# Start-up of the first chunk: tile-by-tile x loads, LayerNorm and PE turn, half-chunk high/low split, k0 and scale loads on the ACT queue, first half of w0 built on ScalarE

A Trainium2 kernel in raw Bass, reviewed for correctness before it was run.

## The reference

~~~python
import numpy as np
import jax
import jax.numpy as jnp
def _softmax(x, axis=-1):
    return jax.nn.softmax(x, axis=axis)
def _gelu(x):
    return jax.nn.gelu(x, approximate=True)
def _silu(x):
    return jax.nn.silu(x)
def _sigmoid(x):
    return jax.nn.sigmoid(x)
def _layernorm(x, axis=-1, eps=1e-05):
    m = jnp.mean(x, axis=axis, keepdims=True)
    v = jnp.var(x, axis=axis, keepdims=True)
    return (x - m) / jnp.sqrt(v + eps)
def _scatter_add(tgt, idx, src, axis=0):
    return tgt.at[idx].add(src)
def _segment_sum(src, seg, n):
    return jax.ops.segment_sum(src, seg, n)
kernel_name = 'mk_macaron_d1_jaxref_r4_8e966c'
def setup_inputs(seed: int=0):
    np.random.seed(seed)
    _w = jnp.asarray
    def _L0_attn_setup():
        import jax, jax.numpy as jnp
        import numpy as np
        B, S, D, H = (4, 512, 256, 16)
        DK = D // H
        key = jax.random.key(seed)
        ks = jax.random.split(key, 5)
        scale = 1.0 / np.sqrt(D)
        x = jax.random.normal(ks[0], (B, S, D), dtype=jnp.float32)
        w_q = jax.random.normal(ks[1], (D, D), dtype=jnp.float32) * scale
        w_k = jax.random.normal(ks[2], (D, D), dtype=jnp.float32) * scale
        w_v = jax.random.normal(ks[3], (D, D), dtype=jnp.float32) * scale
        w_o = jax.random.normal(ks[4], (D, D), dtype=jnp.float32) * scale
        b_o = jnp.zeros((D,), dtype=jnp.float32)
        return {'x': x, 'w_q': w_q, 'w_k': w_k, 'w_v': w_v, 'w_o': w_o, 'b_o': b_o}
    _L0_attn_in = _L0_attn_setup()
    def _L0_ffn_setup():
        import jax, jax.numpy as jnp
        import numpy as np
        import math
        D_IN = 256
        FEATURES = (1024, 1024, 256)
        BATCH, SEQ = (8, 512)
        def _conn_dense(kernel_bool, x):
            w = jnp.where(kernel_bool, jnp.float32(1.0), jnp.float32(-1.0))
            return x @ w
        key = jax.random.key(seed)
        kx, kk0, kk1, kk2 = jax.random.split(key, 4)
        x = jax.random.normal(kx, (BATCH, SEQ, D_IN), dtype=jnp.float32)
        k0 = jax.random.randint(kk0, (2 * D_IN, FEATURES[0]), 0, 2).astype(jnp.bool_)
        k1 = jax.random.randint(kk1, (FEATURES[0], FEATURES[1]), 0, 2).astype(jnp.bool_)
        k2 = jax.random.randint(kk2, (FEATURES[1], FEATURES[2]), 0, 2).astype(jnp.bool_)
        s0 = jnp.asarray(1.0 / math.sqrt(2 * D_IN), dtype=jnp.float32)
        s1 = jnp.asarray(1.0 / math.sqrt(FEATURES[0]), dtype=jnp.float32)
        s2 = jnp.asarray(1.0 / math.sqrt(FEATURES[1]), dtype=jnp.float32)
        return {'x': x, 'k0': k0, 'k1': k1, 'k2': k2, 's0': s0, 's1': s1, 's2': s2}
    _L0_ffn_in = _L0_ffn_setup()
    _d = {'L0_attn_x': _L0_attn_in['x'], 'L0_attn_w_q': _L0_attn_in['w_q'], 'L0_attn_w_k': _L0_attn_in['w_k'], 'L0_attn_w_v': _L0_attn_in['w_v'], 'L0_attn_w_o': _L0_attn_in['w_o'], 'L0_attn_b_o': _L0_attn_in['b_o'], 'L0_ffn_k0': _L0_ffn_in['k0'], 'L0_ffn_k1': _L0_ffn_in['k1'], 'L0_ffn_k2': _L0_ffn_in['k2'], 'L0_ffn_s0': _L0_ffn_in['s0'], 'L0_ffn_s1': _L0_ffn_in['s1'], 'L0_ffn_s2': _L0_ffn_in['s2']}
    _x0 = _d['L0_attn_x']
    _d['L0_attn_x'] = jax.random.normal(jax.random.fold_in(jax.random.key(seed), 1), (2, 2048, 256), dtype=_x0.dtype)
    del _x0
    return _d
def reference(L0_attn_x, L0_attn_w_q, L0_attn_w_k, L0_attn_w_v, L0_attn_w_o, L0_attn_b_o, L0_ffn_k0, L0_ffn_k1, L0_ffn_k2, L0_ffn_s0, L0_ffn_s1, L0_ffn_s2):
    def _L0_attn_ref(x, w_q, w_k, w_v, w_o, b_o):
        import jax, jax.numpy as jnp
        import numpy as np
        B, S, D, H = (4, 512, 256, 16)
        DK = D // H
        b, s, d = x.shape
        q = (x @ w_q.T).reshape(b, s, H, DK).transpose(0, 2, 1, 3)
        k = (x @ w_k.T).reshape(b, s, H, DK).transpose(0, 2, 1, 3)
        v = (x @ w_v.T).reshape(b, s, H, DK).transpose(0, 2, 1, 3)
        scores = jnp.einsum('bhqd,bhkd->bhqk', q, k) / jnp.sqrt(jnp.float32(DK))
        causal = jnp.triu(jnp.ones((s, s), dtype=bool), k=1)
        scores = jnp.where(causal[None, None], jnp.float32(-1000000000.0), scores)
        attn = jax.nn.softmax(scores, axis=-1)
        ctx = jnp.einsum('bhqk,bhkd->bhqd', attn, v)
        ctx = ctx.transpose(0, 2, 1, 3).reshape(b, s, d)
        return ctx @ w_o.T + b_o
    def _L0_ffn_ref(x, k0, k1, k2, s0, s1, s2):
        import jax, jax.numpy as jnp
        import numpy as np
        import math
        D_IN = 256
        FEATURES = (1024, 1024, 256)
        BATCH, SEQ = (8, 512)
        def _conn_dense(kernel_bool, x):
            w = jnp.where(kernel_bool, jnp.float32(1.0), jnp.float32(-1.0))
            return x @ w
        h = jnp.concatenate([x, -x], axis=-1)
        h = s0 * _conn_dense(k0, h)
        h = jax.nn.relu(h) * 2
        h = s1 * _conn_dense(k1, h)
        h = jax.nn.relu(h) * 2
        h = s2 * _conn_dense(k2, h)
        return h
    x = L0_attn_x
    x = x + 0.5 * _L0_ffn_ref(_layernorm(x, axis=-1), L0_ffn_k0, L0_ffn_k1, L0_ffn_k2, L0_ffn_s0, L0_ffn_s1, L0_ffn_s2)
    x = x + _L0_attn_ref(_layernorm(x, axis=-1), L0_attn_w_q, L0_attn_w_k, L0_attn_w_v, L0_attn_w_o, L0_attn_b_o)
    x = x + 0.5 * _L0_ffn_ref(_layernorm(x, axis=-1), L0_ffn_k0, L0_ffn_k1, L0_ffn_k2, L0_ffn_s0, L0_ffn_s1, L0_ffn_s2)
    return x
_drawn_inputs = setup_inputs
def setup_inputs(seed=0):
    import zlib
    import numpy as np
    out = dict(_drawn_inputs(seed))
    spreads = {'L0_attn_b_o': (0.0, 0.1)}
    factors = {}
    for name, (base, spread) in spreads.items():
        noise = np.random.default_rng([zlib.crc32(name.encode()), seed]).standard_normal(out[name].shape)
        drawn = base * np.exp(spread * noise) if base else spread * noise
        out[name] = jnp.asarray(drawn.astype(out[name].dtype))
    for name, factor in factors.items():
        out[name] = (out[name] * factor).astype(out[name].dtype)
    return out
~~~

## The kernel before

This version passed the check below.

Parts that the change does not touch are left out, as marked.

~~~python
from contextlib import ExitStack
import concourse.bass as bass
from concourse import mybir
F32 = mybir.dt.float32
F16 = mybir.dt.float16
U8 = mybir.dt.uint8
U32 = mybir.dt.uint32
ALU = mybir.AluOpType
ACT = mybir.ActivationFunctionType
AX = mybir.AxisListType
RMAX = bass.bass_isa.ReduceOp.max
P = 128
BATCH, SEQ, D = 2, 2048, 256
HEADS, DK = 16, 16
HID = 1024
TOK = BATCH * SEQ
CH = 512
NCH = TOK // CH
TPC = CH // P
DT = D // P
HT = HID // P
EPS = 1e-5
RSQRT_BITS = 0x5F3759DF
X_SCALE = 2.0 ** 8
W0_SCALE = 2.0 ** -4
W1_SCALE = 2.0 ** -8
FFN_UNSCALE = 1.0 / (X_SCALE * W0_SCALE * W1_SCALE)
QK_SCALE = 2.0 ** 3
M_SCALE = 2.0 ** 13
MASK_A, MASK_B = 2.0 ** 15, -60000.0
PAIRS = HEADS // 2
ALL_PAIRS = BATCH * PAIRS
QCH = SEQ // CH
QT = SEQ // P
STEPS = sum(2 * i + 2 for i in range(QCH))
UNITS = sum(TPC * (i + 1) for i in range(QCH))
LEAD = 24
S_USES = UNITS + QCH
ST_BANKS, P_SLOTS = 3, 4
PV_LAG = 3
PV_POINTS = (2, 2, 2, 3, 0, 0, 1, 3, 3, 3, 3, 1, 2, 0, 1, 0, 2, 2, 2, 0)
TURN_DELAY = (2, 7, 4, 3)
ITEM_POINTS = (8, 8, 18, 21, 24, 27, 27, 32, 36, 38, 46, 47, 52, 56, 60, 63, 66, 70, 77, 77, 79, 81, 81, 90,
# ... lines 44 to 57 left out
        self.t_ps = new("t_ps")
        self.xh = new("xh")
        self.xl = new("xl")
        self.x_turned = new("x_turned")
        self.l0_ps = new("l0_ps")
        self.l0_hi = new("l0_hi")
        self.l0_lo = new("l0_lo")
        self.l1_ps = new("l1_ps")
        self.l1_hi = new("l1_hi")
        self.l1_lo = new("l1_lo")
        self.l2_ps = new("l2_ps")
        self.res = new("res")
class PhaseASems:
    def __init__(self, new):
        self.x_in = new("x_in")
        self.k0_in = new("k0_in")
        self.k1_in = new("k1_in")
        self.k2_in = new("k2_in")
        self.w_in = new("w_in")
        self.s_in = new("s_in")
        self.bo_in = new("bo_in")
        self.zero = new("zero")
        self.consts = new("consts")
        self.pick = new("pick")
        self.vones = new("vones")
        self.sgn = new("sgn")
        self.sprep = new("sprep")
        self.w0d = new("w0d")
        self.w0 = new("w0")
        self.w0_right = new("w0_right")
        self.w1 = new("w1")
# ... lines 89 to 171 left out
def build(nc, x, w_q, w_k, w_v, w_o, b_o, k0, k1, k2, s0, s1, s2, out):
    x_chunks = x.rearrange("b (c t p) d -> (b c) p t d", t=TPC, p=P)
    out_chunks = out.rearrange("b (c t p) d -> (b c) p t d", t=TPC, p=P)
    qk_scr = nc.dram_tensor("qk_scr", (2, 2, BATCH * PAIRS * 2 * DK, SEQ), F16).ap()
    v_scr = nc.dram_tensor("v_scr", (BATCH * PAIRS, SEQ, 64), F32).ap()
    ctx_scr = nc.dram_tensor("ctx_scr", (BATCH * PAIRS, P, SEQ), F32).ap()
    with ExitStack() as top:
        def sbuf(stack, name, shape, dt):
            return stack.enter_context(nc.sbuf_tensor(name, shape, dt))
        def psum(stack, name, shape):
            return stack.enter_context(nc.psum_tensor(name, shape, F32))
        def sem(stack, prefix):
            return lambda name: stack.enter_context(nc.semaphore(prefix + name))
# ... lines 185 to 206 left out
        HEAD_ROWS = (slice(0, 64), slice(64, 128))
        SHIFT_ROWS = (slice(64, 66), slice(0, 2))
        ALL_ROWS = (slice(0, 66), slice(0, 128))
        def load_pair(sp, u, pair):
            for h in range(2):
                for g in range(4):
                    rows = slice(h * 64 + g * DK, h * 64 + (g + 1) * DK)
                    src = bass.ds(pair * 2 * DK + h * DK, DK)
                    sp.dma_start(q_part(u, h, rows, slice(0, SEQ)), qk_scr[g // 2, 0, src, :]).then_inc(qk_in[u], 16)
                    sp.dma_start(k_part(u, h, rows, slice(0, SEQ)), qk_scr[g % 2, 1, src, :]).then_inc(qk_in[u], 16)
            sp.dma_start(v_buf[u][:, :, :], v_scr[bass.ds(pair, 1)].rearrange("o (t p) e -> p (o t) e", p=P)).then_inc(v_in[u], 16)
        def k_part(u, h, rows, cols):
            return qk_buf[u][rows, h, cols]
        def q_part(u, h, rows, cols):
            return qk_buf[u][rows, 2 + h, cols]
        ffn_memory = {}
        def ffn_sbuf(n, shape, dt):
            if n not in ffn_memory:
                ffn_memory[n] = sbuf(top, "ffn_" + n, shape, dt)
            return ffn_memory[n]
        def ffn_psum(n, shape):
            if n not in ffn_memory:
                ffn_memory[n] = psum(top, "ffn_" + n, shape)
            return ffn_memory[n]
        def x_tile(c, t):
            return x_res[:, bass.ds(c * TPC + t, 1), :].rearrange("p o d -> p (o d)")
        def x_tiles(c, t, n):
            return x_res[:, bass.ds(c * TPC + t, n), :].rearrange("p o d -> p (o d)")
        def ln_buffers(name):
            return LayerNormBuffers(lambda n, shape, dt: sbuf(top, f"{name}_{n}", shape, dt), LayerNormSems(sem(top, name + "_")))
        def dve_ln_stats(ln, c):
            for t in range(TPC):
                nc.vector.bn_stats(ln.bn[:, t, :], x_tile(c, t)).then_inc(ln.sem.stat, 1)
            wait(nc.vector, ln.sem.stat, c * TPC + TPC)
            nc.vector.sem_inc(ln.sem.gate, 1)
            for t in range(TPC):
                nc.vector.bn_aggr(ln.mv[:, t, :], ln.bn[:, t, :]).then_inc(ln.sem.mv, 1)
            wait(nc.vector, ln.sem.mv, c * TPC + TPC)
            nc.vector.tensor_scalar(ln.ve[:, :], ln.mv[:, :, 1], EPS, None, ALU.add).then_inc(ln.sem.ve, 1)
        def act_ln_sqrt(ln, c):
            wait(nc.scalar, ln.sem.ve, c + 1)
            nc.scalar.activation(ln.sd[:, :], ln.ve[:, :], ACT.Sqrt).then_inc(ln.sem.sd, 1)
        def dve_root(ln):
            bits, guess = ln.nt[:, :].bitcast(U32), ln.sd[:, :].bitcast(U32)
            wait(nc.vector, ln.sem.ve, 1)
            nc.vector.tensor_scalar(bits, ln.ve[:, :].bitcast(U32), 1, None, ALU.logical_shift_right).then_inc(ln.sem.root, 1)
            wait(nc.vector, ln.sem.root, 1)
            nc.vector.tensor_scalar(guess, bits, -1.0, float(RSQRT_BITS), ALU.mult, ALU.add).then_inc(ln.sem.root, 1)
            for n in range(2):
                wait(nc.vector, ln.sem.root, 4 * n + 2)
                nc.vector.tensor_tensor(ln.nt[:, :], ln.sd[:, :], ln.sd[:, :], ALU.mult).then_inc(ln.sem.root, 1)
                wait(nc.vector, ln.sem.root, 4 * n + 3)
                nc.vector.tensor_tensor(ln.rs[:, :], ln.nt[:, :], ln.ve[:, :], ALU.mult).then_inc(ln.sem.root, 1)
                wait(nc.vector, ln.sem.root, 4 * n + 4)
                nc.vector.tensor_scalar(ln.nt[:, :], ln.rs[:, :], -0.5, 1.5, ALU.mult, ALU.add).then_inc(ln.sem.root, 1)
                wait(nc.vector, ln.sem.root, 4 * n + 5)
                nc.vector.tensor_tensor(ln.sd[:, :], ln.sd[:, :], ln.nt[:, :], ALU.mult).then_inc(ln.sem.root, 1)
            wait(nc.vector, ln.sem.root, 10)
        def dve_ln_finish(ln, c, xn_read, roots=1):
            if roots is None:
                dve_root(ln)
                nc.vector.tensor_copy(ln.rs[:, :], ln.sd[:, :]).then_inc(ln.sem.step, 1)
            else:
                wait(nc.vector, ln.sem.sd, c + roots)
                nc.vector.reciprocal(ln.rs[:, :], ln.sd[:, :]).then_inc(ln.sem.step, 1)
            wait(nc.vector, ln.sem.step, c * 4 + 1)
            nc.vector.tensor_tensor(ln.nt[:, :], ln.rs[:, :], ln.rs[:, :], ALU.mult).then_inc(ln.sem.step, 1)
            wait(nc.vector, ln.sem.step, c * 4 + 2)
            nc.vector.tensor_tensor(ln.sd[:, :], ln.nt[:, :], ln.ve[:, :], ALU.mult).then_inc(ln.sem.step, 1)
            wait(nc.vector, ln.sem.step, c * 4 + 3)
            nc.vector.tensor_scalar(ln.nt[:, :], ln.sd[:, :], -0.5, 1.5, ALU.mult, ALU.add).then_inc(ln.sem.step, 1)
            wait(nc.vector, ln.sem.step, c * 4 + 4)
            nc.vector.tensor_tensor(ln.rstd[:, :], ln.rs[:, :], ln.nt[:, :], ALU.mult).then_inc(ln.sem.rstd, 1)
            wait(nc.vector, ln.sem.rstd, c + 1)
            wait(nc.vector, xn_read, c)
            for t in range(TPC):
                ins = nc.vector.tensor_scalar(ln.xn[:, t, :], x_tile(c, t), ln.mv[:, t, 0:1], ln.rstd[:, t:t + 1],
                                              ALU.subtract, ALU.mult)
            ins.then_inc(ln.sem.xn, 1)
        def pe_transpose(ln, ps, done):
            for kt in range(DT):
                for t in range(TPC):
                    ins = nc.tensor.transpose(ps[:, kt, t * P:(t + 1) * P], ln.xn[:, t, kt * P:(kt + 1) * P], ident[:, :])
            ins.then_inc(done, 1)
        def ffn_buffers(name):
            return FfnBuffers(ffn_sbuf, ffn_psum, FfnSems(sem(top, name + "_")))
        def pe_l0(f, c, free, ms=range(HT)):
            if isinstance(c, int) and c == 0:
                wait(nc.tensor, f.sem.xl, 1)
            else:
                wait(nc.tensor, f.sem.x_turned, c * 64)
            for m in ms:
                free(m)
                for kt in range(DT):
                    for part in (f.xh, f.xl):
                        ins = nc.tensor.matmul(f.mm[:, m % 4, :], w0[:, kt, m * P:(m + 1) * P], part[:, kt, :],
                                               start=(kt == 0 and part is f.xh), stop=(kt == DT - 1 and part is f.xl))
                ins.then_inc(f.sem.l0_ps, 1)
        def pe_l1(f, c, ms, free, fill=None, rows=None, fills=()):
            for m in ms:
                free(m)
                for kt in range(HT):
                    if m == 0:
                        wait(nc.tensor, f.sem.l0_lo, c * HT + kt + 1)
                        if rows:
                            rows(kt)
# ... lines 313 to 315 left out
                    if kt == HT - 1:
                        ins.then_inc(f.sem.l1_ps, 1)
                    if fill and kt in fills[m]:
                        fill()
        def pe_l2(f, c, free, fill=None):
            for t in range(TPC):
                if t % 2 == 0:
                    free(t // 2)
                for kt in range(HT):
                    if t == 0:
                        wait(nc.tensor, f.sem.l1_lo, c * HT + kt + 1)
                    for part in (f.h2h, f.h2l):
                        ins = nc.tensor.matmul(f.acc[:, t // 2, t % 2 * D:(t % 2 + 1) * D], part[:, kt, t * P:(t + 1) * P],
                                               w2[:, kt, :], start=(kt == 0 and part is f.h2h),
                                               stop=(kt == HT - 1 and part is f.h2l))
                if t % 2 == 1:
                    ins.then_inc(f.sem.l2_ps, 1)
                if fill and t < TPC - 1:
                    fill()
        def act_x(f, c):
            wait(nc.scalar, f.sem.t_ps, c + 1)
            wait(nc.scalar, f.sem.l0_ps, c * HT)
            nc.scalar.activation(f.xh[:, :, :], f.tr[:, :, :], ACT.Copy, scale=X_SCALE).then_inc(f.sem.xh, 1)
        def dve_x(f, c):
            wait(nc.vector, f.sem.xh, c + 1)
            for kt in range(DT):
                ins = nc.vector.scalar_tensor_tensor(out=f.xl[:, kt, :], in0=f.tr[:, kt, :], scalar=X_SCALE,
                                                     in1=f.xh[:, kt, :], op0=ALU.mult, op1=ALU.subtract)
            ins.then_inc(f.sem.xl, 1)
        def act_x_rows(f, ln, c):
            wait(nc.scalar, ln.sem.xn, c + 1)
            wait(nc.scalar, f.sem.x_turned, (c - 1) * 64)
            nc.scalar.activation(f.xt[:, :, 0, :], ln.xn[:, :, :], ACT.Copy, scale=X_SCALE).then_inc(f.sem.xh, 1)
        def dve_x_rows(f, ln, c):
            wait(nc.vector, f.sem.xh, c + 1)
            nc.vector.scalar_tensor_tensor(out=f.xt[:, :, 1, :], in0=ln.xn[:, :, :], scalar=X_SCALE,
                                           in1=f.xt[:, :, 0, :], op0=ALU.mult, op1=ALU.subtract).then_inc(f.sem.xl, 1)
        def sp_turn_x(sp, f, c):
            wait(sp, f.sem.xl, c + 1)
            wait(sp, f.sem.l0_ps, c * HT)
            for t in range(TPC):
# ... lines 357 to 368 left out
        def dve_x_high(f, c):
            wait(nc.vector, f.sem.t_ps, c + 1)
            nc.vector.tensor_scalar(f.xh[:, :, :], f.tr[:, :, :], X_SCALE, None, ALU.mult).then_inc(f.sem.xh, 1)
        def dve_hidden(f, c, ms, layer):
            hi, lo, src, dst = ((f.sem.l0_hi, f.sem.l0_lo, f.h1h, f.h1l), (f.sem.l1_hi, f.sem.l1_lo, f.h2h, f.h2l))[layer]
            for m in ms:
                wait(nc.vector, hi, c * HT + m + 1)
                nc.vector.scalar_tensor_tensor(out=dst[:, m, :], in0=f.mm[:, m % 4, :], scalar=0.0, in1=src[:, m, :],
                                               op0=ALU.max, op1=ALU.subtract).then_inc(lo, 1)
        def dve_residual(f, c, js=range(2)):
            for j in js:
# ... lines 380 to 391 left out
        def load_ctx(sp, b, i, to=(ctx_in, wgt_in), done=sc.ctx_in, parts=range(2 * DT)):
            for a in range(2):
                for hf in range(DT):
# ... lines 395 to 398 left out
                    for dst, e in zip(to, (0, DK)):
                        sp.dma_start(dst[:, a, hf, :], src[:, e:e + DK, :]).then_inc(done, 16)
        def load_done(c):
            return c * 128
# ... lines 403 to 405 left out
        FIRST_PARTS = ((0, slice(0, 256)), (0, slice(256, CH)), (1, slice(0, CH)))
        def dve_first_inverse(kt, cols):
            wait(nc.vector, sc.wgt_sum, 1)
            nc.vector.reciprocal(wgt_first[:, 0, kt, cols], wgt_first[:, 0, kt, cols]).then_inc(sc.wgt_part, 1)
        def pe_out_proj(pe, c, free, ts=range(TPC)):
            wait(pe, sc.ctx_n, c + 1)
            for t in ts:
# ... lines 413 to 417 left out
                if t % 2 == 1:
                    ins.then_inc(sc.o_ps, 1)
        units = [("unit", t, r) for i in range(QCH) for t in range(TPC * i, TPC * i + TPC) for r in range(i + 1)]
        last_unit = {i: max(n for n, x in enumerate(units) if x[1] // TPC == i) for i in range(QCH)}
# ... lines 422 to 426 left out
        PERIOD = PERIOD[PERIOD.index((0, units[LEAD])):PERIOD.index((1, units[LEAD]))]
        AHEAD = [x for d, x in PERIOD if d == 1]
# ... lines 429 to 444 left out
        ALL_STEPS = ALL_PAIRS * STEPS
        OUT_PROJ_AT = {(STEPS - 7, 2): 0, (STEPS - 6, 0): 1, (STEPS - 6, 2): 2, (STEPS - 5, 0): 3}
        FIRST_SUM_PAIR, FIRST_SUM_STEP = ALL_PAIRS - 3, STEPS - 6
        FIRST_LOAD_PAIRS = range(PAIRS + 1, PAIRS + 5)
        TURN_STEP = STEPS - 2
        EXPS = 4 * STEPS
# ... lines 451 to 476 left out
        s_ps = (fa.tr, fa.acc)
        def pe_item(u, x, slot, done, cols):
            wait(nc.tensor, sb.s_done, done)
            if x[0] == "unit":
                _, t, r = x
# ... lines 482 to 493 left out
            else:
                wait(nc.tensor, sb.m_cols, cols)
                ins = nc.tensor.matmul(s_ps[slot][0:4 * TPC, 0, 0:P], m_col.rearrange("p h a t -> p (h a t)"), ident_h[:, :],
                                       start=True, stop=True)
            ins.then_inc(sb.s_ready, 1)
        def dve_item(u, x, use, slot, chunks):
            wait(nc.vector, sb.s_ready, use + 1)
# ... lines 501 to 513 left out
        def pool_columns(chunks):
# ... lines 515 to 519 left out
            wait(nc.gpsimd, sb.m_hi, chunks + 1)
            nc.gpsimd.tensor_tensor(m_col[:, :, 1, :], m_low[:, :, :], m_col[:, :, 0, :], ALU.subtract).then_inc(sb.m_cols, 1)
        def sp_rows(sp, u, i, use):
            wait(sp, sb.s_done, use + 1)
# ... lines 524 to 531 left out
        with ExitStack() as st:
# ... lines 533 to 555 left out
            def pe_t2(c, last=False):
                wait(nc.tensor, ln2.sem.xn, c + 1)
                if last:
                    wait(nc.tensor, sb.s_done, last_use(0, in_qk))
                pe_transpose(ln2, f.tr, se.t2_ps)
            def pe_qk(c, src, bank_free, fill=None):
                wait(nc.tensor, se.x2_t, c + 1)
                for j in range(2 * DT):
                    bank_free(j)
                    for kt in range(DT):
                        ins = nc.tensor.matmul(f.mm[:, j, :], w_t[:, j // DT, kt, j % DT * P:(j % DT + 1) * P],
                                               src[:, kt, :], start=(kt == 0), stop=(kt == DT - 1))
                    ins.then_inc(se.qk_ps, 1)
                    if fill:
                        fill()
            def pe_v(c, src, bank_free):
                for t in range(TPC):
# ... lines 573 to 577 left out
                    if t % 2 == 1:
                        ins.then_inc(se.v_ps, 1)
            def act_x2(c, dst):
                wait(nc.scalar, se.t2_ps, c + 1)
                if dst is proj_in:
                    wait(nc.scalar, se.v_ps, c * 2)
                nc.scalar.activation(dst[:, :, :], f.tr[:, :, :], ACT.Copy).then_inc(se.x2_t, 1)
            def act_qk(c, js):
                for j in js:
# ... lines 587 to 589 left out
                    nc.scalar.activation(qk_hi[:, j, :], f.mm[:, j, :], ACT.Copy,
                                         scale=qk_scale[:, j // DT:j // DT + 1]).then_inc(se.qk_hi, 1)
            def act_v(c):
                for j in range(2):
                    if j == 0:
                        wait(nc.scalar, se.v_st, c * 64)
                    wait(nc.scalar, se.v_ps, c * 2 + j + 1)
                    nc.scalar.activation(v_pad[:, 2 * j:2 * j + 2, :, 0:DK].rearrange("p t h d -> p (t h) d"),
                                         f.acc[:, j, :].rearrange("p (g d) -> p g d", d=DK),
                                         ACT.Copy).then_inc(se.v_ev, 1)
            proj_last = w_in[:, 0:DT, :, :].rearrange("p n t d -> p n (t d)")
            def dve_qk(c, js):
                for j in js:
                    wait(nc.vector, se.qk_hi, c * 4 + j + 1)
                    nc.vector.scalar_tensor_tensor(out=qk_lo[:, j, :], in0=f.mm[:, j, :],
                                                   scalar=qk_scale[:, j // DT:j // DT + 1], in1=qk_hi[:, j, :],
                                                   op0=ALU.mult, op1=ALU.subtract).then_inc(se.qk_lo, 1)
            @block.sync
            def _(sp):
                sp.dma_start(x_res[:, 0:TPC, :], x_chunks[0]).then_inc(se.x_in, 16)
                for n, s in enumerate((s0, s1, s2)):
                    sp.dma_start(s_in[:, n:n + 1], s.rearrange("(a b) -> a b", a=1).to_broadcast([P, 1])).then_inc(se.s_in, 16)
                sp.dma_start(k0_u8[:, :, :], k0.rearrange("(t p) f -> p t f", p=P)).then_inc(se.k0_in, 16)
                sp.dma_start(k1_u8[:, :, :], k1.rearrange("(t p) f -> p t f", p=P)).then_inc(se.k1_in, 16)
                for n, w in enumerate((w_q, w_k, w_v, w_o)):
                    sp.dma_start(w_in[:, n, :, :], w.rearrange("(t p) d -> p t d", p=P)).then_inc(se.w_in, 16)
                sp.dma_start(k2_u8[:, :, :], k2.rearrange("(t p) f -> p t f", p=P)).then_inc(se.k2_in, 16)
                sp.dma_start(bo_row[:, :], b_o.rearrange("(a d) -> a d", a=1).to_broadcast([P, D])).then_inc(se.bo_in, 16)
                with sp.Fori(1, NCH) as c:
                    wait(sp, se.x_in, c * 16)
                    sp.dma_start(x_res[:, bass.ds(c * TPC, TPC), :],
                                 x_chunks[bass.ds(c, 1)].rearrange("o p t d -> (o p) t d")).then_inc(se.x_in, 16)
                def store(b, i):
                    for n, part in enumerate((qk_hi, qk_lo)):
                        if n == 0:
                            wait(sp, se.qk_lo, b * (QCH * 4) + i * 4 + 4)
                        for j in range(2 * DT):
                            sp.dma_start(qk_scr[n, j // DT, b * D + j % DT * P:b * D + (j % DT + 1) * P, bass.ds(i * CH, CH)],
# ... lines 628 to 648 left out
            def _(pool):
                nc.gpsimd.memset(ident[:, :], 0.0).then_inc(se.zero, 1)
                nc.gpsimd.memset(mask[:, :], 0.0).then_inc(se.zero, 1)
                nc.gpsimd.memset(v_pad[:, :, :, DK:32], 1.0).then_inc(se.vones, 1)
# ... lines 653 to 657 left out
                pool.wait_ge(se.consts, 2)
                nc.gpsimd.tensor_copy(ident_h[:, :], ident[:, :]).then_inc(se.consts, 1)
                pool.wait_ge(se.k1_in, 16)
                pool.wait_ge(se.sprep, 3)
                for hf in range(2):
                    rows = slice(hf * HT // 2, (hf + 1) * HT // 2)
# ... lines 664 to 669 left out
                for u in range(2):
                    nc.gpsimd.memset(k_part(u, 0, SHIFT_ROWS[0], slice(0, SEQ)), M_SCALE).then_inc(sb.rows_const, 1)
                    nc.gpsimd.memset(k_part(u, 1, slice(0, 64), slice(0, SEQ)), 0.0).then_inc(sb.rows_zero, 1)
                    nc.gpsimd.memset(q_part(u, 1, slice(0, 64), slice(0, SEQ)), 0.0).then_inc(sb.rows_zero, 1)
                pool.wait_ge(sb.rows_zero, 4)
                for u in range(2):
                    nc.gpsimd.memset(k_part(u, 1, SHIFT_ROWS[1], slice(0, SEQ)), M_SCALE).then_inc(sb.rows_const, 1)
                nc.gpsimd.memset(pick_row[:, :, :], 0.0).then_inc(se.pick, 1)
                pool.wait_ge(se.pick, 1)
                for n, (rows, cols) in enumerate(((HEAD_ROWS[0], slice(0, 64)), (HEAD_ROWS[1], slice(64, P)))):
# ... lines 680 to 683 left out
                    for hf in range(2):
                        nc.gpsimd.tensor_copy(mask_row[rows, hf, :], mask[rows, cols]).then_inc(se.pick, 1)
                for n, row in enumerate((63, P - 1)):
                    pool.wait_ge(se.pick, 2 * n + 9)
                    for view, value in ((pick_row[:, 1, 0:64], MASK_A), (mask_row[:, 1, :], MASK_B)):
                        nc.gpsimd.affine_select(out=view, in_=view, compare_op=ALU.not_equal, fill=value, base=-row,
                                                pattern=[[0, 64]], channel_multiplier=1).then_inc(se.pick, 1)
                pool.wait_ge(se.bo_in, 16)
                def add_bias(c):
                    pool.wait_ge(ln2.sem.xn, c + 1)
                    pool.sem_inc(sb.gate_pool, 1)
                    for t in range(TPC):
                        nc.gpsimd.tensor_tensor(x_tile(c, t), x_tile(c, t), bo_row[:, :], ALU.add).then_inc(sb.bo_add, 1)
                with pool.Fori(0, NCH - 1) as c:
                    add_bias(c)
                for i in range(2):
                    pool_columns(i)
                add_bias(NCH - 1)
                pool_columns(2)
            @block.vector
            def _(dve):
                dve.wait_ge(se.x_in, 16)
                dve_ln_stats(ln1, 0)
                dve_ln_finish(ln1, 0, f.sem.t_ps)
                dve.wait_ge(se.s_in, 48)
                nc.vector.tensor_scalar(sgn[:, :], s_in[:, :], 0.0, 2.0, ALU.is_ge, ALU.mult).then_inc(se.sgn, 1)
                dve.wait_ge(se.sgn, 1)
                nc.vector.tensor_scalar(s_abs[:, :], sgn[:, :], -1.0, None, ALU.add).then_inc(se.sgn, 1)
                dve.wait_ge(se.sgn, 2)
                nc.vector.tensor_scalar(w0_mul[:, :], s_abs[:, 0:1], 2.0 * W0_SCALE, None, ALU.mult).then_inc(se.sprep, 1)
                nc.vector.tensor_scalar(w1_mul[:, :], s_abs[:, 1:2], 2.0 * W1_SCALE, None, ALU.mult).then_inc(se.sprep, 1)
                nc.vector.tensor_scalar(w1_add[:, :], s_abs[:, 1:2], -W1_SCALE, None, ALU.mult).then_inc(se.sprep, 1)
                nc.vector.tensor_tensor(s_prod[:, :], s_abs[:, 0:2], s_in[:, 0:2], ALU.mult).then_inc(se.sgn, 1)
                left, right = slice(0, HID // 2), slice(HID // 2, HID)
                dve.wait_ge(se.k0_in, 16)
                nc.vector.tensor_tensor(w_diff[:, :, left], k0_u8[:, 0:DT, left], k0_u8[:, DT:, left], ALU.subtract).then_inc(se.w0d, 1)
                dve.wait_ge(se.w0d, 1)
                dve.wait_ge(se.sprep, 1)
                nc.vector.tensor_scalar(w0[:, :, left], w_diff[:, :, left], w0_mul[:, 0:1], None, ALU.mult).then_inc(se.w0, 1)
                dve_x(f, 0)
                nc.vector.tensor_tensor(w_diff[:, :, right], k0_u8[:, 0:DT, right], k0_u8[:, DT:, right], ALU.subtract).then_inc(se.w0d, 1)
                dve_hidden(f, 0, range(HT), 0)
                dve.wait_ge(se.sgn, 3)
                nc.vector.tensor_tensor(s_prod[:, 0:1], s_prod[:, 0:1], s_prod[:, 1:2], ALU.mult).then_inc(se.sgn, 1)
                dve.wait_ge(se.sgn, 4)
                nc.vector.tensor_scalar(ffn_scale[:, :], s_prod[:, 0:1], s_in[:, 2:3], 2.0 * FFN_UNSCALE,
                                        ALU.mult, ALU.mult).then_inc(se.sgn, 1)
                dve.wait_ge(se.k2_in, 16)
                nc.vector.tensor_scalar(w2[:, :, :], k2_u8[:, :, :], 2.0, -1.0, ALU.mult, ALU.add).then_inc(se.w2, 1)
                dve.wait_ge(se.w_in, 64)
                for n in range(2):
                    nc.vector.tensor_reduce(w_max[:, n:n + 1], w_in[:, n, :, :], AX.XY, ALU.max,
                                            apply_absolute_value=True).then_inc(se.wmax, 1)
                dve.wait_ge(se.x_in, 32)
                dve_ln_stats(ln1, 1)
                dve_ln_finish(ln1, 1, f.sem.t_ps)
                dve.wait_ge(se.wamax, 1)
                nc.vector.tensor_scalar(w_lim[:, :], w_amax[:, :], 2.0 ** -60, None, ALU.max).then_inc(se.wchain, 1)
                dve.wait_ge(se.wchain, 1)
                nc.vector.tensor_scalar(w_pow[:, :].bitcast(U32), w_lim[:, :].bitcast(U32), 0x7F800000, None,
# ... lines 744 to 748 left out
                dve.wait_ge(se.wchain, 3)
                nc.vector.tensor_scalar(qk_scale[:, :], w_inv[:, :], QK_SCALE, None, ALU.mult).then_inc(se.wscale, 1)
                dve.wait_ge(se.sgn, 5)
                def chunk(c, first=False):
# ... lines 753 to 763 left out
                def next_ln(c):
                    wait(dve, se.x_in, (c + 3) * 16)
                    dve.sem_inc(se.gate, 1)
                    dve_ln_stats(ln1, c + 2)
# ... lines 768 to 785 left out
                dve_residual(f, c, [0])
                dve_early(n + 2)
                dve_residual(f, c, [1])
                n += 3
                wait(dve, f.sem.res, c * 2 + 2)
                dve_ln_stats(ln2, c)
                dve_ln_finish(ln2, c, se.t2_ps)
                dve_qk(c - 1, range(2 * DT))
                for j in range(2 * DT):
                    dve_qk(c, [j])
                    if j < QK_FILLS:
                        dve_early(n + j)
                assert n == in_qk
            @block.scalar
            def _(act):
                act_ln_sqrt(ln1, 0)
                act_x(f, 0)
                act.wait_ge(se.w0d, 2)
                act.wait_ge(se.sprep, 1)
                nc.scalar.activation(w0[:, :, HID // 2:], w_diff[:, :, HID // 2:], ACT.Copy, scale=w0_mul[:, 0:1]).then_inc(se.w0_right, 1)
                act_hidden(f, 0, range(HT), 0)
                act_ln_sqrt(ln1, 1)
                def act_wt():
                    for n in range(4):
                        act.wait_ge(se.wt_ps, n + 1)
                        nc.scalar.activation(w_t[:, n, :, :], (f.tr, f.acc)[n // 2][:, n % 2, :].rearrange("p (t d) -> p t d", t=DT),
                                             ACT.Copy).then_inc(se.wt, 1)
                def chunk(c, first=False):
                    act_hidden(f, c, range(0, 3), 1)
                    if first:
                        act_wt()
                    else:
                        act_x2(c - 1, proj_in)
                    act_hidden(f, c, range(3, 4), 1)
# ... lines 820 to 828 left out
                act_ln_sqrt(ln1, 2)
                act.wait_ge(se.wscale, 2)
                act.wait_ge(se.vones, 1)
                chunk(1)
                act_ln_sqrt(ln1, 3)
# ... lines 834 to 837 left out
                c = NCH - 1
                act_hidden(f, c, range(0, 3), 1)
                act_x2(c - 1, proj_in)
                act_hidden(f, c, range(3, HT), 1)
                act_qk(c - 1, [0])
                act_ln_sqrt(ln2, c)
                act_qk(c - 1, range(1, 2 * DT))
                act_x2(c, proj_last)
                act_v(c - 1)
                act_qk(c, range(2 * DT))
                nc.scalar.activation(exp_first[:, :], exp_scale[:, :], ACT.Exp)
                act_v(c)
            @block.tensor
            def _(pe):
                pe.wait_ge(se.consts, 2)
                wait(pe, ln1.sem.xn, 1)
                pe_transpose(ln1, f.tr, f.sem.t_ps)
                def pe_wt():
                    pe.wait_ge(se.w_in, 64)
                    for n in range(4):
                        for jt in range(DT):
                            for it in range(DT):
                                ins = nc.tensor.transpose((f.tr, f.acc)[n // 2][:, n % 2, it * D + jt * P:it * D + (jt + 1) * P],
                                                          w_in[:, n, jt, it * P:(it + 1) * P], ident[:, :])
                        ins.then_inc(se.wt_ps, 1)
                def l0_free(c):
                    first = isinstance(c, int) and c == 0
                    def free(m):
                        if first and m == 0:
                            wait(pe, se.w0, 1)
                        if first and m == HT // 2:
                            wait(pe, se.w0_right, 1)
# ... lines 870 to 894 left out
                def qk_free(c):
                    return lambda j: wait(pe, f.sem.l1_lo, (c + 1) * HT + j + 1)
                def v_free(c):
                    return lambda j: wait(pe, f.sem.res, c * 2 + j + 1)
                def chunk(c, first=False):
                    pe_l1(f, c, range(0, 3), l1_free(c, first), rows=w1_rows if first else None)
# ... lines 901 to 941 left out
        with ExitStack() as st:
# ... lines 943 to 1015 left out
            @block.scalar
            def _(act):
                scale_now = act.alloc_register("exp_scale")
                act.reg_load(scale_now, exp_scale[0:1, 0:1].bitcast(U32))
                def evacuate(n):
                    wait(act, se.pv_done, ends[n] - PV_LAG + 1)
                    wait(act, ctx_st[n % 2], n // 2 * 16)
                    nc.scalar.activation(ctx_out[:, n % 2, :], ctx_ps[:, :], ACT.Copy).then_inc(se.ctx_done, 1)
                for g in range(ALL_STEPS):
                    s = g % STEPS
                    for j, (kb, h, c0) in enumerate(step_slots(s)):
                        k = 4 * g + j
                        if k == 4 * (P_SLOTS - 1):
                            act.wait_ge(sa.qk_st, NCH * 128)
                            act.wait_ge(sa.v_st, NCH * 64)
                        wait(act, se.st_ready, k + 1)
                        nc.scalar.activation(probs[:, g % P_SLOTS, j, c0:CH], st_ps[bank(k)][:, c0:CH], ACT.Exp,
                                             scale=scale_now).then_inc(se.exp_done, 1)
                        if j == PV_POINTS[s] and g in ends:
                            evacuate(ends.index(g))
                evacuate(len(ends) - 1)
            @block.tensor
            def _(pe):
# ... lines 1039 to 1042 left out
                def scores(g, j):
# ... lines 1044 to 1051 left out
                    for c in range(0, P, 32):
                        ins = nc.tensor.matmul(st_ps[bank(k)][c:c + 32, c0:CH], k_part(pair % 2, h, rows, slice(kb * P + c, kb * P + c + 32)),
                                               q_part(pair % 2, h, rows, slice(i * CH + c0, (i + 1) * CH)), start=True, stop=True,
                                               tile_position=(0, c))
                    ins.then_inc(se.st_ready, 1)
                def products(g):
                    pair, s = divmod(g, STEPS)
# ... lines 1059 to 1220 left out
_INS = ["L0_attn_x", "L0_attn_w_q", "L0_attn_w_k", "L0_attn_w_v", "L0_attn_w_o", "L0_attn_b_o",
        "L0_ffn_k0", "L0_ffn_k1", "L0_ffn_k2", "L0_ffn_s0", "L0_ffn_s1", "L0_ffn_s2"]
def kernel(**inputs):
# ... lines 1224 to 1228 left out
    for name in _INS:
# ... lines 1230 to 1233 left out
        args.append(nc.dram_tensor(name, a.shape, U8 if a.dtype == np.bool_ else F32, kind="ExternalInput").ap())
    shape = arrays["L0_attn_x"].shape
    args.append(nc.dram_tensor("out", shape, F32, kind="ExternalOutput").ap())
# ... lines 1237 to 1240 left out
~~~

## The change

The change shortens the path from kernel start to the first layer-0 matmul. The first x chunk arrives as four DMAs, so `bn_stats` starts per tile. The PE transposes each normalised tile as soon as the Vector engine has written it, and ScalarE and VectorE split the turned chunk into high and low fp16 parts in two halves of 256 columns. The k0 and scale loads move to the ACT queue, so that they run beside the first LayerNorm, and ScalarE takes over the left half of `w0`.

~~~diff
--- before.py
+++ after.py
@@ -69,8 +69,12 @@
         self.res = new("res")
 class PhaseASems:
     def __init__(self, new):
         self.x_in = new("x_in")
+        self.x_first = [new(f"x_first{t}") for t in range(TPC - 1)]
+        self.xn_first = new("xn_first")
+        self.turn_half = new("turn_half")
+        self.xh_half = new("xh_half")
         self.k0_in = new("k0_in")
         self.k1_in = new("k1_in")
         self.k2_in = new("k2_in")
         self.w_in = new("w_in")
@@ -233,10 +237,12 @@
         def x_tiles(c, t, n):
             return x_res[:, bass.ds(c * TPC + t, n), :].rearrange("p o d -> p (o d)")
         def ln_buffers(name):
             return LayerNormBuffers(lambda n, shape, dt: sbuf(top, f"{name}_{n}", shape, dt), LayerNormSems(sem(top, name + "_")))
-        def dve_ln_stats(ln, c):
+        def dve_ln_stats(ln, c, arrived=None):
             for t in range(TPC):
+                if arrived:
+                    arrived(t)
                 nc.vector.bn_stats(ln.bn[:, t, :], x_tile(c, t)).then_inc(ln.sem.stat, 1)
             wait(nc.vector, ln.sem.stat, c * TPC + TPC)
             nc.vector.sem_inc(ln.sem.gate, 1)
             for t in range(TPC):
@@ -261,9 +267,9 @@
                 nc.vector.tensor_scalar(ln.nt[:, :], ln.rs[:, :], -0.5, 1.5, ALU.mult, ALU.add).then_inc(ln.sem.root, 1)
                 wait(nc.vector, ln.sem.root, 4 * n + 5)
                 nc.vector.tensor_tensor(ln.sd[:, :], ln.sd[:, :], ln.nt[:, :], ALU.mult).then_inc(ln.sem.root, 1)
             wait(nc.vector, ln.sem.root, 10)
-        def dve_ln_finish(ln, c, xn_read, roots=1):
+        def dve_ln_finish(ln, c, xn_read, roots=1, tile_done=None):
             if roots is None:
                 dve_root(ln)
                 nc.vector.tensor_copy(ln.rs[:, :], ln.sd[:, :]).then_inc(ln.sem.step, 1)
             else:
@@ -281,8 +287,10 @@
             wait(nc.vector, xn_read, c)
             for t in range(TPC):
                 ins = nc.vector.tensor_scalar(ln.xn[:, t, :], x_tile(c, t), ln.mv[:, t, 0:1], ln.rstd[:, t:t + 1],
                                               ALU.subtract, ALU.mult)
+                if tile_done and t < TPC - 1:
+                    ins.then_inc(tile_done, 1)
             ins.then_inc(ln.sem.xn, 1)
         def pe_transpose(ln, ps, done):
             for kt in range(DT):
                 for t in range(TPC):
@@ -605,12 +613,11 @@
                                                    scalar=qk_scale[:, j // DT:j // DT + 1], in1=qk_hi[:, j, :],
                                                    op0=ALU.mult, op1=ALU.subtract).then_inc(se.qk_lo, 1)
             @block.sync
             def _(sp):
-                sp.dma_start(x_res[:, 0:TPC, :], x_chunks[0]).then_inc(se.x_in, 16)
-                for n, s in enumerate((s0, s1, s2)):
-                    sp.dma_start(s_in[:, n:n + 1], s.rearrange("(a b) -> a b", a=1).to_broadcast([P, 1])).then_inc(se.s_in, 16)
-                sp.dma_start(k0_u8[:, :, :], k0.rearrange("(t p) f -> p t f", p=P)).then_inc(se.k0_in, 16)
+                for t in range(TPC):
+                    sp.dma_start(x_res[:, t, :], x_chunks[0][:, t, :]).then_inc(se.x_first[t] if t < TPC - 1 else se.x_in, 16)
+                sp.wait_ge(se.k0_in, 16)
                 sp.dma_start(k1_u8[:, :, :], k1.rearrange("(t p) f -> p t f", p=P)).then_inc(se.k1_in, 16)
                 for n, w in enumerate((w_q, w_k, w_v, w_o)):
                     sp.dma_start(w_in[:, n, :, :], w.rearrange("(t p) d -> p t d", p=P)).then_inc(se.w_in, 16)
                 sp.dma_start(k2_u8[:, :, :], k2.rearrange("(t p) f -> p t f", p=P)).then_inc(se.k2_in, 16)
@@ -701,11 +708,15 @@
                 add_bias(NCH - 1)
                 pool_columns(2)
             @block.vector
             def _(dve):
-                dve.wait_ge(se.x_in, 16)
-                dve_ln_stats(ln1, 0)
-                dve_ln_finish(ln1, 0, f.sem.t_ps)
+                def tile_arrived(t):
+                    if t < TPC - 1:
+                        wait(dve, se.x_first[t], 16)
+                    else:
+                        wait(dve, se.x_in, 16)
+                dve_ln_stats(ln1, 0, tile_arrived)
+                dve_ln_finish(ln1, 0, f.sem.t_ps, tile_done=se.xn_first)
                 dve.wait_ge(se.s_in, 48)
                 nc.vector.tensor_scalar(sgn[:, :], s_in[:, :], 0.0, 2.0, ALU.is_ge, ALU.mult).then_inc(se.sgn, 1)
                 dve.wait_ge(se.sgn, 1)
                 nc.vector.tensor_scalar(s_abs[:, :], sgn[:, :], -1.0, None, ALU.add).then_inc(se.sgn, 1)
@@ -714,14 +725,19 @@
                 nc.vector.tensor_scalar(w1_mul[:, :], s_abs[:, 1:2], 2.0 * W1_SCALE, None, ALU.mult).then_inc(se.sprep, 1)
                 nc.vector.tensor_scalar(w1_add[:, :], s_abs[:, 1:2], -W1_SCALE, None, ALU.mult).then_inc(se.sprep, 1)
                 nc.vector.tensor_tensor(s_prod[:, :], s_abs[:, 0:2], s_in[:, 0:2], ALU.mult).then_inc(se.sgn, 1)
                 left, right = slice(0, HID // 2), slice(HID // 2, HID)
+                def x_low(hf):
+                    cols = slice(hf * CH // 2, (hf + 1) * CH // 2)
+                    wait(dve, se.xh_half if hf == 0 else f.sem.xh, 1)
+                    for kt in range(DT):
+                        ins = nc.vector.scalar_tensor_tensor(out=f.xl[:, kt, cols], in0=f.tr[:, kt, cols], scalar=X_SCALE,
+                                                             in1=f.xh[:, kt, cols], op0=ALU.mult, op1=ALU.subtract)
+                    return ins
                 dve.wait_ge(se.k0_in, 16)
                 nc.vector.tensor_tensor(w_diff[:, :, left], k0_u8[:, 0:DT, left], k0_u8[:, DT:, left], ALU.subtract).then_inc(se.w0d, 1)
-                dve.wait_ge(se.w0d, 1)
-                dve.wait_ge(se.sprep, 1)
-                nc.vector.tensor_scalar(w0[:, :, left], w_diff[:, :, left], w0_mul[:, 0:1], None, ALU.mult).then_inc(se.w0, 1)
-                dve_x(f, 0)
+                x_low(0)
+                x_low(1).then_inc(f.sem.xl, 1)
                 nc.vector.tensor_tensor(w_diff[:, :, right], k0_u8[:, 0:DT, right], k0_u8[:, DT:, right], ALU.subtract).then_inc(se.w0d, 1)
                 dve_hidden(f, 0, range(HT), 0)
                 dve.wait_ge(se.sgn, 3)
                 nc.vector.tensor_tensor(s_prod[:, 0:1], s_prod[:, 0:1], s_prod[:, 1:2], ALU.mult).then_inc(se.sgn, 1)
@@ -797,12 +813,21 @@
                         dve_early(n + j)
                 assert n == in_qk
             @block.scalar
             def _(act):
+                act.dma_start(k0_u8[:, :, :], k0.rearrange("(t p) f -> p t f", p=P)).then_inc(se.k0_in, 16)
+                for n, s in enumerate((s0, s1, s2)):
+                    act.dma_start(s_in[:, n:n + 1], s.rearrange("(a b) -> a b", a=1).to_broadcast([P, 1])).then_inc(se.s_in, 16)
                 act_ln_sqrt(ln1, 0)
-                act_x(f, 0)
+                for hf in range(2):
+                    cols = slice(hf * CH // 2, (hf + 1) * CH // 2)
+                    wait(act, se.turn_half if hf == 0 else f.sem.t_ps, 1)
+                    nc.scalar.activation(f.xh[:, :, cols], f.tr[:, :, cols], ACT.Copy,
+                                         scale=X_SCALE).then_inc(se.xh_half if hf == 0 else f.sem.xh, 1)
+                act.wait_ge(se.sprep, 1)
+                act.wait_ge(se.w0d, 1)
+                nc.scalar.activation(w0[:, :, 0:HID // 2], w_diff[:, :, 0:HID // 2], ACT.Copy, scale=w0_mul[:, 0:1]).then_inc(se.w0, 1)
                 act.wait_ge(se.w0d, 2)
-                act.wait_ge(se.sprep, 1)
                 nc.scalar.activation(w0[:, :, HID // 2:], w_diff[:, :, HID // 2:], ACT.Copy, scale=w0_mul[:, 0:1]).then_inc(se.w0_right, 1)
                 act_hidden(f, 0, range(HT), 0)
                 act_ln_sqrt(ln1, 1)
                 def act_wt():
@@ -849,10 +874,18 @@
                 act_v(c)
             @block.tensor
             def _(pe):
                 pe.wait_ge(se.consts, 2)
-                wait(pe, ln1.sem.xn, 1)
-                pe_transpose(ln1, f.tr, f.sem.t_ps)
+                for t in range(TPC):
+                    if t < TPC - 1:
+                        wait(pe, se.xn_first, t + 1)
+                    else:
+                        wait(pe, ln1.sem.xn, 1)
+                    for kt in range(DT):
+                        ins = nc.tensor.transpose(f.tr[:, kt, t * P:(t + 1) * P], ln1.xn[:, t, kt * P:(kt + 1) * P], ident[:, :])
+                    if t == 1:
+                        ins.then_inc(se.turn_half, 1)
+                ins.then_inc(f.sem.t_ps, 1)
                 def pe_wt():
                     pe.wait_ge(se.w_in, 64)
                     for n in range(4):
                         for jt in range(DT):
~~~

## The check

The check is the build for the chip, then a run in the instruction-level simulator with its race detector on. The run must end, and the outputs must be finite and agree with the reference within bounds. The ways it can end:

A. it passes
B. a data race: two accesses to the same memory (SBUF, PSUM or DRAM) that nothing orders, a PSUM bank conflict among them
C. a semaphore race: a wait that different increments can meet, or an increment or clear that is not ordered with a wait and can change what the wait sees
D. deadlock or hang: instructions wait on each other for ever, whether the build finds the cycle, the simulator stops, or the run times out
E. NaN or inf turns up in an output or on the way
F. wrong values: finite, but they differ from the reference by more than the check allows
G. a read of memory that was never written or still holds another tile's data, or an access out of bounds
H. the build refuses the kernel: no space, an operand or instruction that the hardware rules do not allow, or a check of the builder such as low-precision accumulation
I. the chip stops the program with an error

## The review, before the run

**Turned chunk in PSUM, `f.tr` (least trust).** Each `f.tr[:, kt, :]` holds CH = 512 fp32, which is 2 KiB, exactly one bank. There are two banks, one per kt.

Before, `pe_transpose` incremented `t_ps` once after all eight transposes. ScalarE then read both banks, and VectorE read them after `xh`. PE, ACT and DVE had each bank in strict turn.

Now `turn_half` fires after t = 1, when columns 0:256 of both banks are written. ACT then reads `f.tr[:, :, cols]` for columns 0:256. The PE goes on to t = 2 and t = 3, writing columns 256:512 of the same two banks on all 128 partitions. Its only waits are `wait(pe, se.xn_first, t + 1)` and `wait(pe, ln1.sem.xn, 1)`, both signalled by DVE. Nothing makes the PE wait for `xh_half`.

The bytes are disjoint, but the bank and all four quadrants are the same. The Trainium skill's PSUM page says the guard must be per bank and quadrant, and that disjoint columns still collide.

Timing does not save it. The ACT read is 512 elements per partition, roughly 186 + 427 ≈ 610 ns. One DVE tile of 256 fp32 takes roughly 200 to 300 ns, so tiles 2 and 3 reach the PE during that read.

A second pair has the same shape. `x_low(0)` waits only for `xh_half` and reads columns 0:256 on DVE. ACT's second half reads columns 256:512 of the same banks after `t_ps`. No semaphore orders these two. The `s_in` and `k0_in` waits and the left subtraction probably delay DVE enough in time, but they are not an ordering.

The visible code elsewhere hands PSUM over by whole banks: `l2_ps`, `v_ps` and `o_ps` at `t % 2 == 1`, `wt_ps` once per bank. It shows no precedent for sharing a bank.

**x_in and x_first.** Tiles 0 to 2 have their own semaphores. Tile 3 brings `x_in` to 16, so the loop's `wait(sp, se.x_in, c * 16)` and the later wait for 32 keep their meaning. No two in-flight DMAs share a semaphore here. Safe.

**xn.** `tile_done` is incremented for t = 0..2, and the PE waits for 1, 2 and 3. The last tile uses `ln.sem.xn`. Chunk 1 overwrites `xn` only after `t_ps >= 1`, which follows the last transpose. Safe.

**k0 and s_in.** The ACT queue issues one DMA to `k0_in` (16) and three to `s_in` (48); the waits match. SP's wait on `k0_in` depends on nothing from SP, so there is no cycle.

**w_diff and w0.** DVE writes left (`w0d` = 1), then right (`w0d` = 2). ACT waits for 1 before the left read and 2 before the right. `sprep >= 1` covers `w0_mul`, the first of three in-order increments. PE waits for `w0` before m = 0 and `w0_right` before m = 4. Safe.

**xh and xl.** `x_low(1)` waits for `xh` and increments `xl` after both halves, in DVE order. PE's `xl >= 1` therefore covers both parts of both halves. Every column of `xh` and `xl` is written before layer 0.

**Deadlock.** ACT waits for turn_half, t_ps, sprep and w0d(1), then w0d(2). DVE reaches `w0d` = 1 without needing the ACT `w0` work, and `x_low` needs only the earlier ACT halves. The right subtraction comes after that. No cycle.

**Written bits, shapes and numerics.** The transposes do not accumulate. Swapping the kt and t loops leaves the same data, and later transposes in a bank clear bits, not bytes. The arithmetic is unchanged apart from the engine that scales left `w0`, by a power of two times a sign. Six extra semaphores are a small addition, though the total is not visible.

Chances: A 0.22, B 0.69, C 0.02, D 0.02, E 0.005, F 0.015, G 0.01, H 0.015, I 0.005.

Forecast: B.

## The result

The version failed with a data race.

~~~text
PsumBankConflict: PSUM bank conflict (core 0): Activation READ(ffn_tr) and the earlier PE WRITE(ffn_tr) both use PSUM bank 6, partitions 0-31, and nothing orders them: the earlier instruction is PE instruction #7 and engine Activation is only synchronized with PE instructions through #4. Two engines may not access one 2048-byte PSUM bank within the same 32-partition quadrant at the same time, reads included and whether or not their bytes overlap (here partitions 0-127 on PE and 0-127 on Activation): the bank is one single-ported RAM per partition and the hardware does not arbitrate. On trn2 the NEFF runs to completion and NRT reports TRAINIUM_NC_ERROR_TYPE_PSUM_COLLISION (NRT_EXEC_COMPLETED_WITH_ERR, code 1004), a colliding read can return corrupted data and a colliding Activation or DVE write is mostly dropped; measured for every pairing of a PE write, an Activation read or write and a DVE read or write in one block, clean across quadrants and across banks. Order the two with a semaphore wait, or put them on different banks. (neuron-cc's scheduler fences such pairs, in a pass concourse does not run; Tile serializes the accesses to each PSUM bank.)
Prior Instruction I-1448 :  PE Matmult wait:S[ln1_xn]>=1 out=[dt.float32@ffn_tr_set+384:[[1024, 128], [1, 128]]] in=[dt.float32@ident_set:[[128, 128], [1, 128]], dt.float32@ln1_xn_set+768:[[1024, 128], [1, 128]]] start_tensor_calc=True stop_tensor_calc=True is_transpose=True tile_size=(128, 128) tile_position=(0, 0) 
Current Instruction I-1063 : ACT Activation wait:S[a_turn_half]>=1 out=[dt.float16@ffn_x_set:[[2048, 128], [512, 2], [1, 256]]] in=[dt.float32@ffn_tr_set:[[1024, 128], [512, 2], [1, 256]], 0, 256, 0] func=ActivationFunctionType.Copy  update:S[a_xh_half]++1
~~~

## The repair

A later version passed the same check. Against the failing version:

~~~diff
--- before.py
+++ after.py
@@ -723,22 +723,20 @@
                 dve.wait_ge(se.sgn, 2)
                 nc.vector.tensor_scalar(w0_mul[:, :], s_abs[:, 0:1], 2.0 * W0_SCALE, None, ALU.mult).then_inc(se.sprep, 1)
                 nc.vector.tensor_scalar(w1_mul[:, :], s_abs[:, 1:2], 2.0 * W1_SCALE, None, ALU.mult).then_inc(se.sprep, 1)
                 nc.vector.tensor_scalar(w1_add[:, :], s_abs[:, 1:2], -W1_SCALE, None, ALU.mult).then_inc(se.sprep, 1)
                 nc.vector.tensor_tensor(s_prod[:, :], s_abs[:, 0:2], s_in[:, 0:2], ALU.mult).then_inc(se.sgn, 1)
                 left, right = slice(0, HID // 2), slice(HID // 2, HID)
                 def x_low(hf):
                     cols = slice(hf * CH // 2, (hf + 1) * CH // 2)
                     wait(dve, se.xh_half if hf == 0 else f.sem.xh, 1)
-                    for kt in range(DT):
-                        ins = nc.vector.scalar_tensor_tensor(out=f.xl[:, kt, cols], in0=f.tr[:, kt, cols], scalar=X_SCALE,
-                                                             in1=f.xh[:, kt, cols], op0=ALU.mult, op1=ALU.subtract)
-                    return ins
+                    return nc.vector.scalar_tensor_tensor(out=f.xl[:, :, cols], in0=f.tr[:, hf, :].rearrange("p (k n) -> p k n", k=DT),
+                                                          scalar=X_SCALE, in1=f.xh[:, :, cols], op0=ALU.mult, op1=ALU.subtract)
                 dve.wait_ge(se.k0_in, 16)
                 nc.vector.tensor_tensor(w_diff[:, :, left], k0_u8[:, 0:DT, left], k0_u8[:, DT:, left], ALU.subtract).then_inc(se.w0d, 1)
                 x_low(0)
                 x_low(1).then_inc(f.sem.xl, 1)
                 nc.vector.tensor_tensor(w_diff[:, :, right], k0_u8[:, 0:DT, right], k0_u8[:, DT:, right], ALU.subtract).then_inc(se.w0d, 1)
                 dve_hidden(f, 0, range(HT), 0)
                 dve.wait_ge(se.sgn, 3)
                 nc.vector.tensor_tensor(s_prod[:, 0:1], s_prod[:, 0:1], s_prod[:, 1:2], ALU.mult).then_inc(se.sgn, 1)
                 dve.wait_ge(se.sgn, 4)
@@ -815,19 +813,19 @@
             @block.scalar
             def _(act):
                 act.dma_start(k0_u8[:, :, :], k0.rearrange("(t p) f -> p t f", p=P)).then_inc(se.k0_in, 16)
                 for n, s in enumerate((s0, s1, s2)):
                     act.dma_start(s_in[:, n:n + 1], s.rearrange("(a b) -> a b", a=1).to_broadcast([P, 1])).then_inc(se.s_in, 16)
                 act_ln_sqrt(ln1, 0)
                 for hf in range(2):
                     cols = slice(hf * CH // 2, (hf + 1) * CH // 2)
                     wait(act, se.turn_half if hf == 0 else f.sem.t_ps, 1)
-                    nc.scalar.activation(f.xh[:, :, cols], f.tr[:, :, cols], ACT.Copy,
+                    nc.scalar.activation(f.xh[:, :, cols], f.tr[:, hf, :].rearrange("p (k n) -> p k n", k=DT), ACT.Copy,
                                          scale=X_SCALE).then_inc(se.xh_half if hf == 0 else f.sem.xh, 1)
                 act.wait_ge(se.sprep, 1)
                 act.wait_ge(se.w0d, 1)
                 nc.scalar.activation(w0[:, :, 0:HID // 2], w_diff[:, :, 0:HID // 2], ACT.Copy, scale=w0_mul[:, 0:1]).then_inc(se.w0, 1)
                 act.wait_ge(se.w0d, 2)
                 nc.scalar.activation(w0[:, :, HID // 2:], w_diff[:, :, HID // 2:], ACT.Copy, scale=w0_mul[:, 0:1]).then_inc(se.w0_right, 1)
                 act_hidden(f, 0, range(HT), 0)
                 act_ln_sqrt(ln1, 1)
                 def act_wt():
@@ -875,19 +873,19 @@
             @block.tensor
             def _(pe):
                 pe.wait_ge(se.consts, 2)
                 for t in range(TPC):
                     if t < TPC - 1:
                         wait(pe, se.xn_first, t + 1)
                     else:
                         wait(pe, ln1.sem.xn, 1)
                     for kt in range(DT):
-                        ins = nc.tensor.transpose(f.tr[:, kt, t * P:(t + 1) * P], ln1.xn[:, t, kt * P:(kt + 1) * P], ident[:, :])
+                        ins = nc.tensor.transpose(f.tr[:, t // 2, kt * D + t % 2 * P:kt * D + (t % 2 + 1) * P], ln1.xn[:, t, kt * P:(kt + 1) * P], ident[:, :])
                     if t == 1:
                         ins.then_inc(se.turn_half, 1)
                 ins.then_inc(f.sem.t_ps, 1)
                 def pe_wt():
                     pe.wait_ge(se.w_in, 64)
                     for n in range(4):
                         for jt in range(DT):
                             for it in range(DT):
                                 ins = nc.tensor.transpose((f.tr, f.acc)[n // 2][:, n % 2, it * D + jt * P:it * D + (jt + 1) * P],
~~~

## Which parts matter

Each of these was run through the same check:

- only the part of the repair at lines 732 to 735 (from `for kt in range(DT):`) of the failing version: failed with a data race, as before
- only the part of the repair at lines 824 to 824 (from `nc.scalar.activation(f.xh[:, :, cols], f.tr[:, :, cols], ACT.Copy,`) of the failing version: read memory that it had not written, or went out of bounds ("RuntimeError: Attempt to read data for psum tensor ffn_tr (id: 3) accessed memory that's partially uninitialized")
- only the part of the repair at lines 884 to 884 (from `ins = nc.tensor.transpose(f.tr[:, kt, t * P:(t + 1) * P], ln1.xn[:, t,`) of the failing version: read memory that it had not written, or went out of bounds ("RuntimeError: Attempt to read data for psum tensor ffn_tr (id: 3) accessed memory that's partially uninitialized")
- the repair without its part at lines 732 to 735 (from `for kt in range(DT):`) of the failing version: failed with a data race ("PsumBankConflict: PSUM bank conflict (core 0): DVE READ(ffn_tr) and the earlier PE WRITE(ffn_tr) both use PSUM bank 7, partitions 0-31, and nothing orders them: the earlier instruction is PE instruction #8 and engine DVE is only synchronized with PE instructions through #4. Two engines may not access one 2048-byte PSUM bank within the same 32-partition quadrant at the same time, reads included and whether or not their bytes overlap (here partitions 0-127 on PE and 0-127 on DVE): the bank is one single-ported RAM per partition and the hardware does not ar")
- the repair without its part at lines 824 to 824 (from `nc.scalar.activation(f.xh[:, :, cols], f.tr[:, :, cols], ACT.Copy,`) of the failing version: read memory that it had not written, or went out of bounds ("RuntimeError: Attempt to read data for psum tensor ffn_tr (id: 3) accessed memory that's partially uninitialized")
- the repair without its part at lines 884 to 884 (from `ins = nc.tensor.transpose(f.tr[:, kt, t * P:(t + 1) * P], ln1.xn[:, t,`) of the failing version: read memory that it had not written, or went out of bounds ("RuntimeError: Attempt to read data for psum tensor ffn_tr (id: 3) accessed memory that's partially uninitialized")

## Why

**The fault.** The change hands the turned chunk to ScalarE by token columns, while `f.tr` is laid out with one PSUM bank per `kt`. `f.tr[:, kt, :]` is 512 fp32 per partition, which is one 2048-byte bank. Each transpose writes `f.tr[:, kt, t * P:(t + 1) * P]`, so every token tile writes both banks.

The PE issues eight transposes, t outside and kt inside. Numbers 1 to 4 are t = 0 and t = 1. Number 4 carries `ins.then_inc(se.turn_half, 1)`. Numbers 5 to 8 are t = 2 and t = 3, and they wait only for `se.xn_first` and `ln1.sem.xn`, which VectorE raises.

ScalarE's first half waits for `turn_half` and reads `f.tr[:, :, cols]` with columns 0:256 of both banks. It is therefore ordered after number 4 and unordered with 5 to 8. The message says the same: "engine Activation is only synchronized with PE instructions through #4".

The earlier instruction writes at `ffn_tr_set+384` from `ln1_xn_set+768`. Since 384 = 3 × 128 and 768 = 3 × 256, it is t = 3, kt = 0, number 7, in bank 6. It shares no byte with the read, but it shares the bank and all four quadrants.

**The repair.** Three parts give each half of the tokens its own bank.

- Line 884 writes tile t into bank `t // 2` at column `kt * D + t % 2 * P`. Numbers 1 to 4 now fill one bank and 5 to 8 the other.
- Line 824 makes ScalarE read `f.tr[:, hf, :]`, split into k and n. Its first half touches only the bank that `turn_half` covers.
- Lines 732 to 735 make `x_low(hf)` read the same bank as ScalarE's matching half.

This is a cure: the unordered accesses no longer meet in a bank.

**What the parts show.** Lines 732 to 735 alone leave PE and ScalarE as they were, and the same race comes back. Line 824 alone, or all but line 884, makes ScalarE read a whole bank of which, in the old layout, `turn_half` covers only columns 0:256. Line 884 alone, or all but line 824, makes it read a second bank that `turn_half` does not cover. Those four runs read unwritten PSUM.

All but lines 732 to 735 gives a conflict between DVE and PE number 8 in bank 7. `x_low(0)` waits only for `xh_half`, so it too is ordered only after number 4. The failing version has the same missing order: `x_low(0)` reads columns 0:256 of both banks. All three parts are needed together.

**Not involved.** The repair leaves alone the four x loads, `xn_first`, the move of the k0 and scale loads to the ACT queue, and the left half of `w0` on ScalarE. The repaired version passed with them.

**Not settled.** The check stopped at the first conflict. Two more pairs follow from the code but no run of the failing version reported them: `x_low(0)` against PE, and `x_low(0)` against ScalarE's second half. The repair separates both by bank. The message shows a missing order and does not say whether the two accesses overlapped in simulated time.

Making ScalarE's first half wait for `f.sem.t_ps` would order it after all eight transposes, but would give up the early start and leave the DVE and ScalarE reads unordered (not run).

## On a chip

Yes, whenever the accesses overlap in time. The Trainium skill's PSUM page reports that a TensorE write and a ScalarE read of one bank and quadrant, disjoint columns included, raise `PSUM_COLLISION` (status 1004) on trn2, and that colliding reads mostly return wrong data. That they would overlap here rests only on estimated durations; no chip run is shown.

## The review in hindsight

The review was right, and the deciding step was to compute the size of `f.tr[:, kt, :]` as one bank. It then counted which transposes lie behind `turn_half`: "Nothing makes the PE wait for `xh_half`." The tool reported exactly that pair, with #4 as the last synchronised PE instruction.

There is one real gap. The review paired `x_low(0)` only with ScalarE's second half, and did not name it against PE's transposes for t = 2 and t = 3. `x_low(0)` waits for `xh_half`, which follows only `turn_half`, so that order is missing too. The run without lines 732 to 735 failed on just this kind of pair, DVE against PE number 8. A repair guided by the review's list alone could have left it out.

## What to carry to other kernels

When a hand-over of a PSUM tile is cut into pieces so that a reader can start early, work out which banks each piece occupies. Disjoint columns of one bank and quadrant still conflict on trn2.

List every engine that touches the tile, and for each pair count how far its semaphore really synchronises it with the other's instructions. If the pieces should overlap in time, lay the tile out so that each piece has its own bank, and change the writer and every reader together: each partial repair tried here failed.
